# A change to a kernel

A Trainium2 kernel in Tile for eight cores. Each change is traced through the code before it is run; then its result is given, and at the end why.

## The inputs

From the reference program:

~~~python
kernel_name = 'mk_xattn_ffn_d1_seqx_r8_7d4d0a'
~~~

The reference program's inputs, by name, type and shape, before any split over the cores:

~~~text
x: bfloat16 [32, 128, 128]
ctx_1024: bfloat16 [32, 128, 128]
L0_xattn_W_qkv: bfloat16 [128, 3072]
L0_xattn_W_out: bfloat16 [1024, 128]
L0_xattn_b_out: bfloat16 [128]
L0_ffn_Wg: bfloat16 [16, 128]
L0_ffn_bg: bfloat16 [16]
L0_ffn_Wgu: bfloat16 [16, 128, 256]
L0_ffn_bgu: bfloat16 [16, 256]
L0_ffn_Wd: bfloat16 [16, 128, 128]
L0_ffn_bd: bfloat16 [16, 128]
~~~

## The kernel

This version passes the check below.

~~~python
import concourse.bass as bass
from concourse import mybir
from concourse.dve_ops import TENSOR_ADD_SAT
from concourse.libnrt import CoreAddress, get_dma_mask_from_physical, logical_to_physical_core_id
F32 = mybir.dt.float32
BF = mybir.dt.bfloat16
FH = mybir.dt.float16
ACT = mybir.ActivationFunctionType
ALU = mybir.AluOpType
AX = mybir.AxisListType
ENG = mybir.EngineType
B8 = ("core_a", "core_b", "hbm")
NB, NH, NE, T = 4, 16, 16, 512
NNEG = 14
ORDER = [14, 15] + list(range(14))
DVE_H = (5, 10, 14, 15)
SAFE_LO, SAFE_HI = 1e-16, 1e16
GMAX = 11.914 / (1.0 + 2.718281828459045 ** -11.914)
def input_shard_spec():
    return {"x": (B8, None, None), "ctx_1024": (B8, None, None)}
def kernel(tc, ins, outs):
    nc = tc.nc
    x, ctx = ins["x"], ins["ctx_1024"]
    out = outs[0]
    V, S, P, G = nc.vector, nc.scalar, nc.tensor, nc.gpsimd
    with tc.sbuf_pool(name="const", bufs=1) as cp, tc.sbuf_pool(name="work", bufs=3) as wp, \
            tc.sbuf_pool(name="slow", bufs=1) as fp, \
            tc.tile_pool(name="ps", bufs=1, space=bass.MemoryType.PSUM) as pp, \
            tc.manual_schedule(engines={ENG.PE, ENG.Activation, ENG.DVE}):
        def bank(dt=F32):
            return pp.tile([128, 512 if dt == F32 else 1024], dt, tag="bk", name="bk", bufs=6)
        def half():
            return bank(FH)
        x2t = [pp.tile([128, 4, 128], F32, name=f"x2t{k}") for k in range(2)]
        x2p = [x2t[b % 2][:, b // 2] for b in range(NB)]
        xt = cp.tile([128, NB, 128], BF, name="xt")
        ct = cp.tile([128, NB, 128], BF, name="ct")
        wqkv = cp.tile([128, 3072], BF, name="wqkv")
        wout = cp.tile([128, 8, 128], BF, name="wout")
        wgu = cp.tile([128, NE, 256], BF, name="wgu")
        wd = cp.tile([128, NE, 128], BF, name="wd")
        sm = cp.tile([16, 128 + 256], BF, name="sm")
        bd = cp.tile([128, 128], BF, name="bd")
        brow = cp.tile([128, 128 + 16], BF, name="brow")
        W = ins["L0_xattn_W_qkv"]
        S.preload_act_table_set("natural_log_exp_and_others")
        idh = cp.tile([128, 128], FH, name="idh")
        idb = cp.tile([128, 128], BF, name="idb")
        one0 = cp.tile([128, 128], BF, name="one0")
        epsr = cp.tile([128, 1], F32, name="epsr")
        v = cp.tile([128, NB, NH, 65], FH, name="v")
        sel = cp.tile([128, NE, 128], FH, name="sel")
        cwT = cp.tile([128, T], FH, name="cwT")
        wz = cp.tile([128, T], BF, name="wz")
        V.memset(idh[:], 0.0)
        V.memset(wz[:], 0.0)
        V.memset(epsr[:], 1e-5)
        V.memset(brow[:], 0.0)
        V.memset(bd[:], 0.0)
        V.memset(one0[:], 0.0)
        V.memset(one0[0:1], 1.0)
        onec = cp.tile([128, 1], BF, name="onec")
        G.memset(onec[:], 1.0)
        nc.sync.dma_start(out=xt[:], in_=x[:, :, :].rearrange("b p d -> p b d"))
        S.dma_start(out=ct[:], in_=ctx[:, :, :].rearrange("b p d -> p b d"))
        nc.sync.dma_start(out=wqkv[:, 1024:2048], in_=W[:, 1024:2048])
        S.dma_start(out=wqkv[:, 2048:3072], in_=W[:, 2048:3072])
        nc.sync.dma_start(out=wqkv[:, 0:1024], in_=W[:, 0:1024])
        nc.sync.dma_start(out=wout[:], in_=ins["L0_xattn_W_out"][:, :].rearrange("(c p) d -> p c d", p=128))
        nc.sync.dma_start(out=sm[:, 0:128], in_=ins["L0_ffn_Wg"][:, :])
        nc.sync.dma_start(out=sm[:, 128:384], in_=ins["L0_ffn_bgu"][:, :])
        nc.sync.dma_start(out=brow[0:1, 0:128], in_=ins["L0_xattn_b_out"][:].unsqueeze(0))
        nc.sync.dma_start(out=brow[0:1, 128:144], in_=ins["L0_ffn_bg"][:].unsqueeze(0))
        nc.sync.dma_start(out=bd[0:16], in_=ins["L0_ffn_bd"][:, :])
        nc.sync.dma_start(out=wgu[:], in_=ins["L0_ffn_Wgu"][:, :, :].rearrange("e h f -> h e f"))
        nc.sync.dma_start(out=wd[:], in_=ins["L0_ffn_Wd"][:, :, :].rearrange("e f h -> f e h"))
        G.affine_select(out=idh[:], in_=idh[:], pattern=[[-1, 128]], compare_op=ALU.not_equal,
                        fill=1.0, base=0, channel_multiplier=1)
        V.tensor_copy(idb[:], idh[:])
        G.memset(v[:, :, :, 64:65], 1.0)
        G.memset(cwT[:], 0.0)
        G.memset(sel[:], 0.0)
        for lo, hi, f in ((0, NNEG, -1.0 / 1.702), (NNEG, NE, 1.0 / 1.702)):
            G.affine_select(out=sel[:, lo:hi], in_=sel[:, lo:hi], pattern=[[-1, hi - lo], [0, 128]],
                            compare_op=ALU.not_equal, fill=f, base=-lo, channel_multiplier=1)
        pw = bank()
        for i in range(7):
            P.matmul(pw[:], wz[:, 0:128], wz[:], start=True, stop=True)
        xl = [xt[:, b] for b in range(NB)]
        xl2 = x2p
        rsall = cp.tile([128, 2, NB], F32, name="rsall")
        mvall = cp.tile([128, 2, NB, 2], F32, name="mvall")
        def ln_stats(src, bs, k):
            st = wp.tile([128, NB, 6], F32, name="st")
            for b in bs:
                V.bn_stats(out=st[:, b], in_=src[b])
            for b in bs:
                V.bn_aggr(out=mvall[:, k, b], in_=st[:, b])
        def ln_rstd(bs, k):
            s = slice(bs[0], bs[-1] + 1)
            lv = wp.tile([128, NB], F32, name="lv")
            S.activation(lv[:, s], mvall[:, k, s, 1], ACT.Ln, bias=epsr[:])
            S.activation(rsall[:, k, s], lv[:, s], ACT.Exp, scale=-0.5)
        def ln_apply(dst, src, b, k, eng):
            eng.tensor_scalar(out=dst[:, b], in0=src[b], scalar1=mvall[:, k, b, 0:1], scalar2=rsall[:, k, b:b + 1],
                              op0=ALU.subtract, op1=ALU.mult)
        xn = cp.tile([128, NB, 128], FH, name="xn")
        cT = cp.tile([128, T], BF, name="cT")
        xnT = cp.tile([128, T], FH, name="xnT")
        kT = cp.tile([128, 8, T], FH, name="kT")
        qT = cp.tile([128, 8, T], FH, name="qT")
        def cp_to(eng, o, i):
            if eng == "A":
                S.copy(o, i)
            else:
                V.tensor_copy(o, i)
        def proj(kind, j, eng):
            for i in range(2):
                p = bank()
                if kind == "v":
                    P.matmul(p[:], cT[:, j * 128:(j + 1) * 128], wqkv[:, 2048 + i * 512:2048 + (i + 1) * 512], start=True, stop=True)
                    cp_to(eng[i], v[:, j, i * 8:i * 8 + 8, 0:64], p[:].rearrange("p (h d) -> p h d", d=64))
                    continue
                dst, base, rhs = (kT, 1024, cT) if kind == "k" else (qT, 0, xnT)
                P.matmul(p[:], wqkv[:, base + (j + i) * 128:base + (j + i + 1) * 128], rhs[:], start=True, stop=True)
                cp_to(eng[i], dst[:, j + i], p[:])
        ln_stats(xl, [0, 1], 0)
        ln_rstd([0, 1], 0)
        ln_stats(xl, [2, 3], 0)
        ln_rstd([2, 3], 0)
        p = bank(BF)
        for b in range(NB):
            P.transpose(p[:, b * 128:(b + 1) * 128], ct[:, b], idb[:])
        ln_apply(xn, xl, 0, 0, V)
        V.tensor_copy(cT[:], p[:, 0:T])
        ln_apply(xn, xl, 1, 0, V)
        ln_apply(xn, xl, 2, 0, V)
        ln_apply(xn, xl, 3, 0, V)
        proj("k", 0, "AA")
        p = bank(FH)
        for b in range(NB):
            P.transpose(p[:, b * 128:(b + 1) * 128], xn[:, b], idh[:])
        V.tensor_copy(xnT[:], p[:, 0:T])
        proj("k", 2, "AV")
        proj("q", 0, "VA")
        proj("v", 0, "AV")
        proj("q", 2, "VA")
        proj("k", 4, "AV")
        proj("q", 4, "VA")
        rcall = cp.tile([128, NB, NH], F32, name="rcall")
        pd, et, ot, oTt, pot, ptt, pl = {}, {}, {}, {}, {}, {}, {}
        def hb(n):
            return n % 2, n // 2
        def rcv(n, a):
            hf, b = hb(n)
            return rcall[:, b, hf * 8 + a * 4:hf * 8 + a * 4 + 4]
        def dots(n):
            hf, b = hb(n)
            bs = slice(b * 128, (b + 1) * 128)
            pd[n] = [bank(), bank()]
            for i in range(8):
                r = slice((i % 2) * 64, (i % 2) * 64 + 64)
                j = hf * 4 + i // 2
                P.matmul(pd[n][i % 2][:, (i // 2) * 128:(i // 2 + 1) * 128], kT[r, j, bs], qT[r, j, bs], start=True, stop=True)
        def expo(n):
            et[n] = [wp.tile([128, 4, 128], BF, name=f"e{a}") for a in range(2)]
            for a in range(2):
                S.activation(et[n][a][:].rearrange("p h q -> p (h q)"), pd[n][a][:], ACT.Exp, scale=0.125)
        def av(n, a):
            hf, b = hb(n)
            pot[n, a] = bank()
            for i in range(4):
                P.matmul(pot[n, a][:, i * 65:i * 65 + 65], et[n][a][:, i], v[:, b, hf * 8 + 2 * i + a], start=True, stop=True)
        def pov(n, a):
            return pot[n, a][:, 0:260].rearrange("p (h d) -> p h d", d=65)
        def rec(n, a):
            V.reciprocal(rcv(n, a), pov(n, a)[:, :, 64])
        def norm(n, a):
            if a == 0:
                ot[n] = wp.tile([128, 4, 2, 64], FH, name="o")
            V.tensor_tensor(out=ot[n][:, :, a], in0=pov(n, a)[:, :, 0:64], in1=rcv(n, a).unsqueeze(2).to_broadcast([128, 4, 64]), op=ALU.mult)
        def tr(n):
            of = ot[n][:].rearrange("p h a d -> p (h a d)")
            ptt[n] = half()
            for j in range(4):
                P.transpose(ptt[n][:, j * 128:(j + 1) * 128], of[:, j * 128:(j + 1) * 128], idh[:])
        def oev(n, eng):
            oTt[n] = wp.tile([128, 4, 128], FH, name="oT")
            cp_to(eng, oTt[n][:].rearrange("p j q -> p (j q)"), ptt[n][:, 0:512])
        def outp(n):
            hf, b = hb(n)
            for j in range(4):
                P.matmul(x2p[b], oTt[n][:, j], wout[:, hf * 4 + j], start=False, stop=False, skip_group_check=True)
        xn2 = cp.tile([128, NB, 128], FH, name="xn2")
        xn2T = cp.tile([128, T], FH, name="xn2T")
        wgT = cp.tile([128, 16], BF, name="wgT")
        bs17 = cp.tile([128, 16], F32, name="bs17")
        b7 = cp.tile([128, 16], F32, name="b7")
        bu1 = cp.tile([128, 16], F32, name="bu1")
        m8 = cp.tile([128, NB, 8], F32, name="m8")
        mid = cp.tile([128, NB], F32, name="mid")
        lg = cp.tile([128, NB, 16], F32, name="lg")
        mk = cp.tile([128, NB, 16], F32, name="mk")
        cw = cp.tile([128, NB, 16], FH, name="cw")
        def prep():
            pb = bank(BF)
            P.transpose(pb[:, 0:16], sm[:, 0:128], idb[0:16, 0:16])
            P.transpose(pb[:, 16:32], sm[:, 128:384:2], idb[0:16, 0:16])
            P.transpose(pb[:, 32:48], sm[:, 129:384:2], idb[0:16, 0:16])
            V.tensor_copy(wgT[:], pb[:, 0:16])
            V.tensor_scalar(out=bs17[:], in0=pb[:, 16:32], scalar1=1.702, scalar2=None, op0=ALU.mult)
            V.tensor_scalar(out=b7[:], in0=pb[:, 32:48], scalar1=-1.0, scalar2=7.0, op0=ALU.mult, op1=ALU.add)
            V.tensor_scalar(out=bu1[:], in0=pb[:, 32:48], scalar1=1.0, scalar2=None, op0=ALU.add)
        def x2init():
            for b in range(NB):
                P.matmul(x2p[b], idb[:], xt[:, b], start=(b < 2), stop=False, skip_group_check=True)
                P.matmul(x2p[b], one0[:], brow[:, 0:128], start=False, stop=False, skip_group_check=True)
            P.matmul(x2t[0][:, 2], wz[:, 0:128], wz[:, 0:128], start=False, stop=False, skip_group_check=True)
        def warm(k):
            for i in range(k):
                P.matmul(x2t[0][:, 2], wz[:, 0:128], wz[:, 0:128], start=False, stop=False, skip_group_check=True)
        def xn2tr(b):
            ptt["x", b] = half()
            P.transpose(ptt["x", b][:, 0:128], xn2[:, b], idh[:])
        def xn2ev(b, eng="V"):
            cp_to(eng, xn2T[:, b * 128:(b + 1) * 128], ptt["x", b][:, 0:128])
        def logits(b):
            pl[b] = bank()
            P.matmul(pl[b][:, 0:16], xn2T[:, b * 128:(b + 1) * 128], wgT[:], start=True, stop=False)
            P.matmul(pl[b][:, 0:16], one0[:], brow[:, 128:144], start=False, stop=True)
        def route(b):
            L = pl[b][:, 0:16]
            V.max(out=m8[:, b], in_=L)
            V.tensor_tensor(out=mid[:, b:b + 1], in0=m8[:, b, 0:1], in1=m8[:, b, 1:2], op=ALU.add)
            V.tensor_scalar(out=mk[:, b], in0=L, scalar1=m8[:, b, 1:2], scalar2=0.5, op0=ALU.is_ge, op1=ALU.mult)
            V.tensor_scalar(out=lg[:, b], in0=L, scalar1=2.0, scalar2=mid[:, b:b + 1], op0=ALU.mult, op1=ALU.subtract)
        extra = {-2: [("k", 6, "AV"), ("q", 6, "VA"), ("v", 1, "AV")], -1: [("v", 2, "AV"), ("v", 3, "VA")]}
        for n in range(-2, 8):
            if n + 2 < 8:
                dots(n + 2)
                expo(n + 2)
            for kind, j, eng in extra.get(n, []):
                proj(kind, j, eng)
            if n == -1:
                x2init()
            if 0 <= n + 1 < 8:
                for a in range(2):
                    av(n + 1, a)
                rec(n + 1, 0)
                rec(n + 1, 1)
            if 0 <= n:
                tr(n)
                if n == 7:
                    ln_apply(xn2, xl2, 2, 1, V)
                oev(n, "V" if n in (3, 5, 7) else "A")
            if 0 <= n + 1 < 8:
                norm(n + 1, 0)
                norm(n + 1, 1)
            if 0 <= n - 1:
                outp(n - 1)
            if n == 0:
                prep()
            if n == 6:
                route(0)
            if n in (4, 6):
                xn2tr((n - 4) // 2)
                xn2ev((n - 4) // 2)
            if n in (5, 7):
                logits((n - 5) // 2)
            if n in (3, 5):
                ln_apply(xn2, xl2, (n - 3) // 2, 1, V)
            if n in (2, 4, 6):
                ln_stats(xl2, [(n - 2) // 2], 1)
                ln_rstd([(n - 2) // 2], 1)
        warm(4)
        xn2tr(2)
        xn2ev(2, "A")
        outp(7)
        route(1)
        logits(2)
        ln_stats(xl2, [3], 1)
        warm(18)
        ln_rstd([3], 1)
        route(2)
        S.preload_act_table_set("silu_and_others")
        ln_apply(xn2, xl2, 3, 1, V)
        xn2tr(3)
        warm(4)
        xn2ev(3)
        logits(3)
        pgs, ss, us, ht, pcs = {}, {}, {}, {}, {}
        def gu(i):
            e = ORDER[i]
            pgs[i] = [bank(), bank()]
            for k in range(2):
                P.matmul(pgs[i][k][:], wgu[:, e, k:256:2], xn2T[:], start=True, stop=True)
        def silu(i):
            e = ORDER[i]
            ss[i] = wp.tile([128, T], BF, name="s", bufs=5)
            S.activation(ss[i][:], pgs[i][0][:], ACT.Silu, scale=1.702, bias=bs17[:, e:e + 1])
        def gate(i):
            e = ORDER[i]
            if i not in ss:
                silu(i)
            us[i] = wp.tile([128, T], BF, name="u", bufs=5)
            if e < NNEG:
                r = wp.tile([128, T], FH, name="r", bufs=4)
                S.activation(r[:], pgs[i][1][:], ACT.Relu, scale=-1.0, bias=b7[:, e:e + 1])
                V.tensor_scalar(out=us[i][:], in0=r[:], scalar1=8.0, scalar2=6.0, op0=ALU.subtract, op1=ALU.min)
            else:
                V.custom_op(TENSOR_ADD_SAT, out=us[i][:], in0=pgs[i][1][:], in1=bu1[:, e:e + 1].to_broadcast([128, T]), s0=8.0, s1=-6.0)
        def selmm(i):
            pcs[i] = bank()
            P.matmul(pcs[i][:], sel[:, ORDER[i]], cwT[:], start=True, stop=True)
        def mul(i):
            sc = wp.tile([128, T], BF, name="sc")
            V.scalar_tensor_tensor(out=sc[:], in0=ss[i][:], scalar=GMAX, in1=pcs[i][:], op0=ALU.min, op1=ALU.mult)
            ht[i] = wp.tile([128, T], BF, name="h", bufs=4)
            (V if i in DVE_H else G).tensor_tensor(out=ht[i][:], in0=sc[:], in1=us[i][:], op=ALU.mult)
        def down(i):
            for b in range(NB):
                P.matmul(x2p[b], ht[i][:, b * 128:(b + 1) * 128], wd[:, ORDER[i]], start=False, stop=(i == NE - 1),
                         skip_group_check=True)
        good = cp.tile([128, 68], BF, name="good")
        chk = cp.tile([128, 68], BF, name="chk")
        flg = cp.tile([1, 1], mybir.dt.int32, name="flg")
        for o, w, src in ((0, 64, rcall[:].rearrange("p b h -> p (b h)")), (64, 4, rsall[:, 1])):
            G.tensor_scalar(out=good[:, o:o + w], in0=src, scalar1=SAFE_LO, scalar2=None, op0=ALU.is_ge)
            G.tensor_scalar(out=chk[:, o:o + w], in0=src, scalar1=SAFE_HI, scalar2=None, op0=ALU.is_le)
        G.tensor_tensor(out=good[:], in0=chk[:], in1=good[:], op=ALU.mult)
        def check():
            pf = bank()
            P.matmul(pf[0:1, 0:68], onec[:], good[:], start=True, stop=True)
            V.tensor_reduce(out=flg[:], in_=pf[0:1, 0:68], axis=AX.X, op=ALU.min)
        def fallback():
            def f32(name, shape, src, eng):
                t = fp.tile(shape, F32, name=name)
                eng.tensor_copy(t[:], src)
                return t
            def bk():
                return pp.tile([128, 512], F32, tag="bk", name="bk", bufs=6)
            idf = f32("idf", [128, 128], idh[:], V)
            wqf = f32("wqf", [128, 3072], wqkv[:], V)
            wof = f32("wof", [128, 8, 128], wout[:], V)
            wgf = f32("wgf", [128, 16], wgT[:], V)
            x2f = fp.tile([128, NB, 128], F32, name="x2f")
            for b in range(NB):
                two = []
                for src in (xt, ct):
                    f = fp.tile([128, 128], F32, name="f", bufs=2)
                    if src is xt:
                        V.tensor_scalar(out=f[:], in0=xt[:, b], scalar1=mvall[:, 0, b, 0:1], scalar2=rsall[:, 0, b:b + 1],
                                        op0=ALU.subtract, op1=ALU.mult)
                    else:
                        V.tensor_copy(f[:], ct[:, b])
                    p = bk()
                    P.transpose(p[:, 0:128], f[:], idf[:])
                    fT = fp.tile([128, 128], F32, name="fT", bufs=2)
                    V.tensor_copy(fT[:], p[:, 0:128])
                    two.append(fT)
                qk = fp.tile([128, 2, 8, 128], F32, name="qk")
                for w in range(2):
                    for j in range(8):
                        p = bk()
                        P.matmul(p[:, 0:128], wqf[:, w * 1024 + j * 128:w * 1024 + j * 128 + 128], two[w][:], start=True, stop=True)
                        V.tensor_copy(qk[:, w, j], p[:, 0:128])
                vf = fp.tile([128, 1024], F32, name="vf")
                for i in range(2):
                    p = bk()
                    P.matmul(p[:], two[1][:], wqf[:, 2048 + i * 512:2560 + i * 512], start=True, stop=True)
                    V.tensor_copy(vf[:, i * 512:(i + 1) * 512], p[:])
                of = fp.tile([128, 1024], F32, name="of")
                mx = fp.tile([128, NH], F32, name="mx")
                su = fp.tile([128, NH], F32, name="su")
                for h in range(NH):
                    r = slice((h % 2) * 64, (h % 2) * 64 + 64)
                    p = bk()
                    P.matmul(p[:, 0:128], qk[r, 0, h // 2], qk[r, 1, h // 2], start=True, stop=True)
                    V.tensor_reduce(out=mx[:, h:h + 1], in_=p[:, 0:128], axis=AX.X, op=ALU.max)
                    V.tensor_scalar(out=mx[:, h:h + 1], in0=mx[:, h:h + 1], scalar1=-0.125, scalar2=None, op0=ALU.mult)
                    ef = fp.tile([128, 128], F32, name="f", bufs=2)
                    S.activation(ef[:], p[:, 0:128], ACT.Exp, scale=0.125, bias=mx[:, h:h + 1])
                    V.tensor_reduce(out=su[:, h:h + 1], in_=ef[:], axis=AX.X, op=ALU.add)
                    V.reciprocal(su[:, h:h + 1], su[:, h:h + 1])
                    p = bk()
                    P.transpose(p[:, 0:128], ef[:], idf[:])
                    eT = fp.tile([128, 128], F32, name="eT", bufs=2)
                    V.tensor_copy(eT[:], p[:, 0:128])
                    p = bk()
                    P.matmul(p[:, 0:64], eT[:], vf[:, h * 64:h * 64 + 64], start=True, stop=True)
                    V.tensor_scalar(out=of[:, h * 64:h * 64 + 64], in0=p[:, 0:64], scalar1=su[:, h:h + 1], scalar2=None, op0=ALU.mult)
                oT = fp.tile([128, 8, 128], F32, name="oTf")
                for j in range(8):
                    p = bk()
                    P.transpose(p[:, 0:128], of[:, j * 128:(j + 1) * 128], idf[:])
                    V.tensor_copy(oT[:, j], p[:, 0:128])
                p = bk()
                for j in range(8):
                    P.matmul(p[:, 0:128], oT[:, j], wof[:, j], start=(j == 0), stop=(j == 7))
                V.tensor_tensor(out=x2f[:, b], in0=p[:, 0:128], in1=xt[:, b], op=ALU.add)
                p = bk()
                P.matmul(p[:, 0:128], one0[:], brow[:, 0:128], start=True, stop=True)
                V.tensor_tensor(out=x2f[:, b], in0=p[:, 0:128], in1=x2f[:, b], op=ALU.add)
                st = fp.tile([128, 6], F32, name="stf")
                mv = fp.tile([128, 2], F32, name="mvf")
                V.bn_stats(out=st[:], in_=x2f[:, b])
                V.bn_aggr(out=mv[:], in_=st[:])
                S.activation(mv[:, 1:2], mv[:, 1:2], ACT.Ln, bias=epsr[:])
                S.activation(mv[:, 1:2], mv[:, 1:2], ACT.Exp, scale=-0.5)
                f = fp.tile([128, 128], F32, name="f", bufs=2)
                V.tensor_scalar(out=f[:], in0=x2f[:, b], scalar1=mv[:, 0:1], scalar2=mv[:, 1:2], op0=ALU.subtract, op1=ALU.mult)
                p = bk()
                P.transpose(p[:, 0:128], f[:], idf[:])
                fT = fp.tile([128, 128], F32, name="fT", bufs=2)
                V.tensor_copy(fT[:], p[:, 0:128])
                V.tensor_copy(xn2T[:, b * 128:(b + 1) * 128], p[:, 0:128])
                p = bk()
                P.matmul(p[:, 0:16], fT[:], wgf[:], start=True, stop=True)
                V.tensor_copy(lg[:, b], p[:, 0:16])
                p = bk()
                P.matmul(p[:, 0:16], one0[:], brow[:, 128:144], start=True, stop=True)
                V.tensor_tensor(out=lg[:, b], in0=p[:, 0:16], in1=lg[:, b], op=ALU.add)
                V.max(out=m8[:, b], in_=lg[:, b])
                V.tensor_scalar(out=mk[:, b], in0=lg[:, b], scalar1=m8[:, b, 1:2], scalar2=None, op0=ALU.is_ge)
                V.tensor_scalar(out=lg[:, b], in0=lg[:, b], scalar1=m8[:, b, 0:1], scalar2=None, op0=ALU.subtract)
                S.activation(lg[:, b], lg[:, b], ACT.Exp)
                V.tensor_tensor(out=mk[:, b], in0=mk[:, b], in1=lg[:, b], op=ALU.mult)
                V.tensor_reduce(out=mid[:, b:b + 1], in_=mk[:, b], axis=AX.X, op=ALU.add)
                V.reciprocal(mid[:, b:b + 1], mid[:, b:b + 1])
                V.tensor_scalar(out=cw[:, b], in0=mk[:, b], scalar1=mid[:, b:b + 1], scalar2=None, op0=ALU.mult)
                pt = pp.tile([128, 1024], FH, tag="bk", name="bk", bufs=6)
                P.transpose(pt[0:16, 0:128], cw[:, b], idh[:])
                V.tensor_copy(cwT[0:16, b * 128:(b + 1) * 128], pt[0:16, 0:128])
            for e in range(NE):
                p = bk()
                P.matmul(p[:], wgu[:, e, 0:256:2], xn2T[:], start=True, stop=True)
                sf = fp.tile([128, T], F32, name="sf")
                S.activation(sf[:], p[:], ACT.Silu, scale=1.702, bias=bs17[:, e:e + 1])
                V.tensor_scalar(out=sf[:], in0=sf[:], scalar1=GMAX, scalar2=(-1.0 if e < NNEG else 1.0), op0=ALU.min, op1=ALU.mult)
                p = bk()
                P.matmul(p[:], wgu[:, e, 1:256:2], xn2T[:], start=True, stop=True)
                uf = fp.tile([128, T], F32, name="uf")
                V.tensor_scalar(out=uf[:], in0=p[:], scalar1=bu1[:, e:e + 1], scalar2=8.0, op0=ALU.add, op1=ALU.min)
                V.tensor_scalar(out=uf[:], in0=uf[:], scalar1=-6.0, scalar2=None, op0=ALU.max)
                V.tensor_tensor(out=uf[:], in0=uf[:], in1=sf[:], op=ALU.mult)
                p = bk()
                P.matmul(p[:], sel[:, e], cwT[:], start=True, stop=True)
                hf = fp.tile([128, T], BF, name="hf")
                V.tensor_tensor(out=hf[:], in0=p[:], in1=uf[:], op=ALU.mult)
                for b in range(NB):
                    P.matmul(x2p[b], hf[:, b * 128:(b + 1) * 128], wd[:, e], start=(e == 0 and b < 2), stop=False, skip_group_check=True)
            for b in range(NB):
                P.matmul(x2p[b], cwT[:, b * 128:(b + 1) * 128], bd[:], start=False, stop=(b >= 2), skip_group_check=True)
                V.tensor_tensor(out=mine[:, b * 128:(b + 1) * 128], in0=x2p[b], in1=x2f[:, b], op=ALU.add)
        gu(0)
        gu(1)
        route(3)
        silu(0)
        pcw = half()
        th = cp.tile([128, NB, 16], F32, name="th")
        S.activation(th[:], lg[:], ACT.Tanh, scale=0.5)
        V.scalar_tensor_tensor(out=cw[:], in0=th[:], scalar=1.0, in1=mk[:], op0=ALU.add, op1=ALU.mult)
        for b in range(NB):
            P.transpose(pcw[0:16, b * 128:(b + 1) * 128], cw[:, b], idh[:])
        gate(0)
        V.tensor_copy(cwT[0:16], pcw[0:16, 0:512])
        gate(1)
        selmm(0)
        gu(2)
        selmm(1)
        for b in range(NB):
            P.matmul(x2p[b], cwT[:, b * 128:(b + 1) * 128], bd[:], start=False, stop=False, skip_group_check=True)
        for i in range(NE):
            if i + 2 < NE:
                gate(i + 2)
            mul(i)
            if i + 3 < NE:
                gu(i + 3)
            if i + 2 < NE:
                selmm(i + 2)
            if i >= 2:
                down(i - 2)
            if i == 4:
                check()
        flag = nc.values_load(flg[:], engines=(ENG.PE, ENG.Activation, ENG.DVE), min_val=0, max_val=128)
        down(NE - 2)
        down(NE - 1)
        mine = cp.tile([128, T], BF, name="mine")
        for k in range(2):
            cp_to("VA"[k], mine[:].rearrange("p (h k d) -> p k h d", k=2, d=128)[:, k], x2t[k][:, 0:2])
        with tc.If(flag != 128, preferred_fallthrough_block=False):
            fallback()
        every = nc.dram_tensor("every", [7, NB, 128, 128], BF)
        for i in range(2):
            (nc.sync, S)[i].dma_start(out=out[2 * i:2 * i + 2].rearrange("b p d -> p b d"),
                                      in_=mine[:].rearrange("p (b d) -> p b d", b=NB)[:, 2 * i:2 * i + 2])
        with tc.collective(replica_groups=[list(range(8))], shared_outs=[every[:]], sems=1) as cc:
            (recv,) = cc.sems
            for arm in tc.SwitchCoreId([ENG.Pool, ENG.SP, ENG.Activation], n=256):
                rank = arm.logical % 8
                to = [logical_to_physical_core_id(arm.logical - rank + r, arm.node_id_4) for r in range(8)]
                masks = [get_dma_mask_from_physical(q, to[0]) for q in to]
                if rank:
                    dst = CoreAddress.from_physical(to[0])
                    cc.remote_dma(every[rank - 1].rearrange("b p d -> p b d"), mine[:].rearrange("p (b d) -> p b d", b=NB),
                                  remote_sem=recv, pid=dst.pnc, routing_id=dst.rid, dma_engine_mask=masks[rank])
                else:
                    cc.wait_entry_barrier(synchronizes=[every[:]])
                    cc.wait_inc(recv, sum(bin(m).count("1") for m in masks[1:]), acquire=[every[:]])
                    for i in range(2):
                        lo, hi = (0, 4) if i == 0 else (4, 7)
                        (nc.sync, S)[i].dma_start(out=out[4 + 4 * lo:4 + 4 * hi].rearrange("b p d -> (b p d)").rearrange("(k n) -> k n", n=2048),
                                                  in_=every[lo:hi].rearrange("r b p d -> (r b p d)").rearrange("(k n) -> k n", n=2048))
~~~

## The check

Each version is built for the chip and then run in the instruction-level simulator with its race detector on. The run must end, and the outputs must be finite and agree with the reference within bounds. A version can fail by a data race, a semaphore race, a deadlock, NaN or inf, wrong values, a read of memory that it has not written, or a refusal by the build. The simulator fills memory that was never written with NaN and refuses most reads of bytes that still belong to an earlier tile. Tile gives a tile its slot at its first write; tiles of one tag take their slots in the order in which the code first writes them, while other ready work may be reordered; a deadlock over slots is found when the kernel is built.

## Change 1, to the kernel above

~~~diff
--- before.py
+++ after.py
@@ -26,7 +26,7 @@
     with tc.sbuf_pool(name="const", bufs=1) as cp, tc.sbuf_pool(name="work", bufs=3) as wp, \
             tc.sbuf_pool(name="slow", bufs=1) as fp, \
             tc.tile_pool(name="ps", bufs=1, space=bass.MemoryType.PSUM) as pp, \
-            tc.manual_schedule(engines={ENG.PE, ENG.Activation, ENG.DVE}):
+            tc.manual_schedule(engines={ENG.PE, ENG.Activation, ENG.DVE, ENG.Pool}):
         def bank(dt=F32):
             return pp.tile([128, 512 if dt == F32 else 1024], dt, tag="bk", name="bk", bufs=6)
         def half():
@@ -78,11 +78,6 @@
                         fill=1.0, base=0, channel_multiplier=1)
         V.tensor_copy(idb[:], idh[:])
         G.memset(v[:, :, :, 64:65], 1.0)
-        G.memset(cwT[:], 0.0)
-        G.memset(sel[:], 0.0)
-        for lo, hi, f in ((0, NNEG, -1.0 / 1.702), (NNEG, NE, 1.0 / 1.702)):
-            G.affine_select(out=sel[:, lo:hi], in_=sel[:, lo:hi], pattern=[[-1, hi - lo], [0, 128]],
-                            compare_op=ALU.not_equal, fill=f, base=-lo, channel_multiplier=1)
         pw = bank()
         for i in range(7):
             P.matmul(pw[:], wz[:, 0:128], wz[:], start=True, stop=True)
@@ -98,9 +93,7 @@
                 V.bn_aggr(out=mvall[:, k, b], in_=st[:, b])
         def ln_rstd(bs, k):
             s = slice(bs[0], bs[-1] + 1)
-            lv = wp.tile([128, NB], F32, name="lv")
-            S.activation(lv[:, s], mvall[:, k, s, 1], ACT.Ln, bias=epsr[:])
-            S.activation(rsall[:, k, s], lv[:, s], ACT.Exp, scale=-0.5)
+            G.tensor_scalar(out=rsall[:, k, s], in0=mvall[:, k, s, 1], scalar1=1e-5, scalar2=-0.5, op0=ALU.add, op1=ALU.pow)
         def ln_apply(dst, src, b, k, eng):
             eng.tensor_scalar(out=dst[:, b], in0=src[b], scalar1=mvall[:, k, b, 0:1], scalar2=rsall[:, k, b:b + 1],
                               op0=ALU.subtract, op1=ALU.mult)
@@ -147,6 +140,11 @@
         proj("q", 2, "VA")
         proj("k", 4, "AV")
         proj("q", 4, "VA")
+        G.memset(cwT[:], 0.0)
+        G.memset(sel[:], 0.0)
+        for lo, hi, f in ((0, NNEG, -1.0 / 1.702), (NNEG, NE, 1.0 / 1.702)):
+            G.affine_select(out=sel[:, lo:hi], in_=sel[:, lo:hi], pattern=[[-1, hi - lo], [0, 128]],
+                            compare_op=ALU.not_equal, fill=f, base=-lo, channel_multiplier=1)
         rcall = cp.tile([128, NB, NH], F32, name="rcall")
         pd, et, ot, oTt, pot, ptt, pl = {}, {}, {}, {}, {}, {}, {}
         def hb(n):
@@ -272,6 +270,7 @@
             if n in (2, 4, 6):
                 ln_stats(xl2, [(n - 2) // 2], 1)
                 ln_rstd([(n - 2) // 2], 1)
+        S.preload_act_table_set("silu_and_others")
         warm(4)
         xn2tr(2)
         xn2ev(2, "A")
@@ -282,7 +281,6 @@
         warm(18)
         ln_rstd([3], 1)
         route(2)
-        S.preload_act_table_set("silu_and_others")
         ln_apply(xn2, xl2, 3, 1, V)
         xn2tr(3)
         warm(4)
~~~

### Trace

1. The diff, hunk by hunk.
 - `manual_schedule(engines={..., ENG.Pool})`: Pool instructions now keep the order of the code.
 - The memsets of `cwT` and `sel` and the two `affine_select` calls leave the place after `G.memset(v...)`.
 - `ln_rstd`: Ln and Exp on Scalar with tile `lv` become one `G.tensor_scalar` with add and pow; it reads `mvall[:, k, s, 1]`, writes `rsall[:, k, s]`.
 - The removed `cwT`/`sel` block reappears after `proj("q", 4, "VA")`.
 - `S.preload_act_table_set("silu_and_others")` moves from after `route(2)` to just after the `n` loop, before `warm(4)`.

2. Operands of the new Pool op. `mvall` is SBUF F32 `[128, 2, NB, 2]`; the slice `[:, k, 0:2, 1]` is `[128, 2]` with step 2. `rsall[:, k, 0:2]` is `[128, 2]`. Both are in SBUF, so the Trainium skill's rule that GpSimd cannot touch PSUM is not met. Both scalars are immediates. The kernel already runs `G.tensor_scalar` with `is_ge` on SBUF. Is `ALU.pow` allowed on Pool? The printed lines use it nowhere else, and the Trainium skill does not say; an add followed by pow is a two-op form of the same instruction. This stays a small open risk of refusal.

3. Values. Before: exp(-0.5·ln(var + 1e-5)). After: (var + 1e-5)^(-0.5). The same function; op0 is add with 1e-5, op1 is pow with exponent -0.5, with the running value as base. Variance from `bn_aggr` at index 1 is nonnegative, so the base is at least 1e-5 and no NaN arises. `epsr` stays written by `V.memset(epsr[:], 1e-5)` and is read in `fallback`.

4. Order of data. `V.bn_aggr(out=mvall[:, k, b])` writes on DVE; Pool reads; `ln_apply` on DVE reads `rsall`. Each crosses engines on tracked tiles, so Tile sets the semaphores. First trip: stats of b=0,1, Pool rstd 0:2, stats 2,3, rstd 2:4. Middle trip, n=4: stats of b=1, rstd of slot 1, then `ln_apply` at n=5. Last: b=3 after `outp(7)`, rstd, then `ln_apply(xn2, xl2, 3, 1, V)`. Every read follows its write.

5. Could fixed Pool order form a cycle? Pool order: onec memset, idh `affine_select`, v ones, rstd 0:2, rstd 2:4, cwT and sel setup, rstd k=1 for b=0..2 in the loop, rstd 3, good/chk, then the muls. The idh select waits on `V.memset(idh[:])`, first on DVE; `V.tensor_copy(idb[:], idh[:])` waits on Pool and precedes `ln_stats` on DVE. Pool's first rstd waits on that later DVE work; DVE's `ln_apply` waits on rstd. No edge points backwards.

6. Pool tail. The `good` block reads `rcall` and `rsall[:, 1]`, complete after rstd 3. Then `mul(i)` for i not in `DVE_H` reads `sc` and `us` from DVE. With `sc` at three buffers, mul(3)'s `sc` needs Pool's mul(0) finished, which waits only for earlier DVE writes. `ht` has four buffers, freed by `down(i)`: in trip i, `mul(i)` precedes `down(i-2)`, so slot reuse at i needs `down(i-4)`, issued in trip i-2. This closes.

7. Moved setup. First readers of `cwT`: `V.tensor_copy(cwT[0:16], ...)`, after `gate(0)`; then `selmm(0)` and the `bd` matmuls. First reader of `sel`: `selmm(0)`. The new block is still far above all of these, and the memset of `cwT` still precedes the partial copy, so rows 16 to 127 are zero. The select reads `sel` after its own memset; Pool to Pool, and the same pairing was in the old block.

8. Is the early silu table harmful? Between the new place and the old stand `xn2ev(2, "A")`, an `S.copy`, and `ln_rstd([3], 1)`, which no longer uses Scalar. The Trainium skill says cheap functions such as copy sit in every set. All `expo(n)` precede it. Later functions are Silu, Relu, Tanh, unchanged. In `fallback`, Exp and Ln appear as before, with the compiler inserting loads, as that skill describes.

9. Space and tags. `lv` disappears from pool `work`; nothing grows. PSUM tag `bk` has no change in first-write order.

10. Weighing. The riskiest new access is Pool's write of `rsall` between two DVE operations; the tracked edges from `bn_aggr` and to `ln_apply` close it. The open remainder is legality of pow on Pool and any builder check. A pass is expected.

Verdict before the run: it passes the check (chance of passing: 85 in 100).

### Result

The version was refused by the build.

~~~text
AssertionError: tensor_scalar on nc.gpsimd: op0=add and op1=pow must each be one of bypass, add, subtract, mult, max, min, is_equal, is_gt, is_ge, is_le, is_lt, the Pool engine's TENSOR_SCALAR op set (neuron-cc: NCC_IXCG966 "Instruction engine check failed (Pool)"; a bit-vector op pair is a Vector-engine-only form there, NCC_IBIR766). not_equal and the bit-vector ops run on nc.vector.tensor_scalar; divide, pow, mod and abs_max on neither engine's tensor_scalar
~~~

## Trying a fix

The message refuses a `tensor_scalar` on `nc.gpsimd` with op0=add and op1=pow: add is in the Pool set and pow is not. Only the new line in `ln_rstd` has that pair; step 2 left its legality open. No other printed line uses pow, so there is no second slip. The message bars pow from Vector's `tensor_scalar` too, so changing the engine cures nothing. A repair has to supply w^(-0.5), with w = variance + 1e-5, from add, mult and a reciprocal. Restoring Ln and Exp would put table work behind the early silu preload. Newton's step y(1.5 - 0.5wy²), started at 2/(1+w), keeps the iteration on Pool. That start never exceeds w^(-0.5), so the iterates rise towards the root.

~~~diff
--- before.py
+++ after.py
@@ -94,5 +94,14 @@
         def ln_rstd(bs, k):
             s = slice(bs[0], bs[-1] + 1)
-            G.tensor_scalar(out=rsall[:, k, s], in0=mvall[:, k, s, 1], scalar1=1e-5, scalar2=-0.5, op0=ALU.add, op1=ALU.pow)
+            hv = wp.tile([128, NB], F32, name="hv")
+            yq = wp.tile([128, NB], F32, name="yq")
+            V.tensor_scalar(out=yq[:, s], in0=mvall[:, k, s, 1], scalar1=0.5, scalar2=0.500005, op0=ALU.mult, op1=ALU.add)
+            V.reciprocal(rsall[:, k, s], yq[:, s])
+            G.tensor_scalar(out=hv[:, s], in0=mvall[:, k, s, 1], scalar1=-0.5, scalar2=-0.000005, op0=ALU.mult, op1=ALU.add)
+            for _ in range(16):
+                G.tensor_tensor(out=yq[:, s], in0=rsall[:, k, s], in1=rsall[:, k, s], op=ALU.mult)
+                G.tensor_tensor(out=yq[:, s], in0=yq[:, s], in1=hv[:, s], op=ALU.mult)
+                G.tensor_scalar(out=yq[:, s], in0=yq[:, s], scalar1=1.5, scalar2=None, op0=ALU.add)
+                G.tensor_tensor(out=rsall[:, k, s], in0=rsall[:, k, s], in1=yq[:, s], op=ALU.mult)
         def ln_apply(dst, src, b, k, eng):
             eng.tensor_scalar(out=dst[:, b], in0=src[b], scalar1=mvall[:, k, b, 0:1], scalar2=rsall[:, k, b:b + 1],
~~~

Every Pool op is now add or mult on SBUF, and Vector's reciprocal is already used. Sixteen steps, each growing a small start by nearly 1.5, reach the root from w = 1e-5 up to about 1e5; far larger variances would come out too small. The two new tiles take 32 data bytes per partition and buffer. All waits follow code order, so no cycle appears. The main risks are an input variance outside that range and a fault the refusal hid. Chance of passing: 88 in 100.

The patched version passed the check.

The pass confirms that the refused form was the fault and that the Newton form agrees within bounds on these inputs; it proves neither the stated variance range nor, unrun there, the patched version on a chip. The patch cures the fault. It gives up accuracy at very large variances, and per call it adds two Vector operations and puts 65 Pool instructions in the place of one. "A repair has to supply" is too strict: giving Ln and Exp back to Scalar would also remove the refused pair, at the price that the try names. "Every Pool op is now add or mult" holds only inside `ln_rstd`: `good` uses `is_ge`.

## Why change 1 failed

The deciding rule comes from the message: both ops of a Pool `tensor_scalar` have to be in that engine's set for this instruction, whatever the data, the schedule or the order of Pool's work. Before the change, Scalar's `ACT.Ln` and `ACT.Exp` computed the root, so no Pool instruction had to raise to a power.

On a chip. The build refuses this version, so no program exists and nothing reaches a chip.

The trace in hindsight. Step 2 went wrong. It asked "Is `ALU.pow` allowed on Pool?", noted that nothing printed uses it, and then leaned on "an add followed by pow is a two-op form of the same instruction". That assumes that a legal instruction takes any op, from Pool calls that use only `is_ge` and `is_le`. Step 10 carried the point as an open remainder, and the verdict still put the pass at 85.

The printed code gave a warning: it computes the same value as `ACT.Ln` followed by `ACT.Exp` with `scale=-0.5`, and none of its `tensor_scalar` calls uses pow. That is a hint, not proof; the set itself comes from the message.

Step 7 slipped in naming `V.tensor_copy(cwT[0:16], ...)` among the first readers of `cwT`: that copy writes `cwT`, and the first reader is `selmm(0)`. The order that the step concludes still holds.

To carry over. When a change moves arithmetic to another engine, check each ALU op against that engine's set for that very instruction; a `tensor_scalar` that works on Pool with a comparison says nothing about pow in it.
